# A change to a kernel

A Trainium2 kernel in raw Bass. Each change is traced through the code before it is run; then its result is given, and at the end why.

## The inputs

From the reference program:

~~~python
kernel_name = 'mk_adaln_d1_jaxref_r4_555c22'
~~~

The reference program's inputs, by name, type and shape:

~~~text
L0_attn_x: float32 [4, 512, 512]
L0_attn_Wq: float32 [512, 2048]
L0_attn_bq: float32 [2048]
L0_attn_Wk: float32 [512, 2048]
L0_attn_bk: float32 [2048]
L0_attn_Wv: float32 [512, 2048]
L0_attn_bv: float32 [2048]
L0_attn_Wo: float32 [2048, 512]
L0_attn_bo: float32 [512]
L0_ffn_gate_weight: float32 [8, 512]
L0_ffn_w_gate: float32 [8, 352, 512]
L0_ffn_w_up: float32 [8, 352, 512]
L0_ffn_w_down: float32 [8, 512, 352]
L0_ffn_sw_gate: float32 [704, 512]
L0_ffn_sw_up: float32 [704, 512]
L0_ffn_sw_down: float32 [512, 704]
L0_c: float32 [4, 512]
L0_wmod: float32 [512, 3072]
~~~

## The kernel

This version passes the check below. Parts that the changes do not touch are left out, as marked.

~~~python
from contextlib import ExitStack
import numpy as np
import concourse.bass as bass
from concourse import mybir
F32 = mybir.dt.float32
F32R = mybir.dt.float32r
I32 = mybir.dt.int32
U32 = mybir.dt.uint32
ALU = mybir.AluOpType
ACT = mybir.ActivationFunctionType
AX_X = mybir.AxisListType.X
P = 128
D = 512
DC = D // P
B = 4
T = 512
TT = T // P
NT = B * TT
N = B * T
H = 16
HP = H // 2
HD = H * P
NIT = HP * B
TRI = TT * (TT + 1) // 2 * P
E = 8
F = 352
FC = 3
FK = [P, P, F - 2 * P]
NX = E + 2
WG, WU, WD = 0, DC * F, 2 * DC * F
WE = 2 * DC * F + FC * D
NCH = 4 * NIT
CH = NX * WE // NCH
NSLOT = 2 * NT + E - 1
NB1 = 6
NB2 = NT - NB1
R0 = NT + NB1
Z0 = R0 + NSLOT
NJ = Z0 + NB2
# ... lines 40 to 44 left out
W1 = 2 * W0
# ... lines 46 to 52 left out
GATHER = [t for k in range(NB1) for t in (NB1 + k, k)] + list(range(2 * NB1, NT))
# ... lines 54 to 59 left out
PT_AT = [0, T, 2 * T]
# ... lines 61 to 65 left out
PT_LEN = [T, T, 2 * P]
# ... lines 67 to 109 left out
COEFS = [("iota", NT * E), ("keep", E * NT), ("edges", E * NT), ("one_e", E), ("tiles", NSLOT * E),
         ("lane", P), ("slot_tile", NOH), ("token", NT)]
COEF_AT = {name: sum(w for _, w in COEFS[:i]) for i, (name, _) in enumerate(COEFS)}
COEF_W = sum(w for _, w in COEFS)
def coefficients():
    e, t, j = np.arange(E), np.arange(NT), np.arange(NSLOT)
# ... lines 116 to 125 left out
    flat = np.concatenate([np.asarray(rows[name], np.float32) for name, _ in COEFS])
# ... lines 127 to 129 left out
def adaln_layer(nc, x, wq, bq, wk, bk, wv, bv, wo, bo, gate_t, wexp, c_t, wmod, ident_in, causal_in,
                tri_in, coef_in, out):
    ctx = ExitStack()
    with ctx:
        def sem(name):
            return ctx.enter_context(nc.semaphore(name))
        def sbuf(scope, name, shape, dt=F32):
            return scope.enter_context(nc.sbuf_tensor(name, shape, dt))
        def dram(name, shape, dt=F32):
            return nc.dram_tensor(name, shape, dt, kind="Internal").ap()
        mod_d = dram("mod_rows", (B, 6 * D))
        q_d = dram("q_transposed", (B, H, P, T))
        k_d = dram("keys", (NIT, P, 2, 2, T))
        h_d = dram("h_parts", (2, 2, P, 2, T))
        wx_hi_d = dram("experts_hi", (P, NX * WE))
# ... lines 145 to 150 stand in the diff
        bq_c = sbuf(ctx, "bq_c", [P, H])
        bk_c = sbuf(ctx, "bk_c", [P, H])
        bv_c = sbuf(ctx, "bv_c", [P, H])
        modc = sbuf(ctx, "modc", [P, 2, DC, B])
        bo_b = sbuf(ctx, "bo_b", [P, D])
        acc = sbuf(ctx, "acc", [P, NT, D])
        mh = sbuf(ctx, "minus_half", [P, TT])
        stat = sbuf(ctx, "stat", [P, TT, 6])
# ... lines 159 to 165 left out
        acc_cols = acc[:, :, :].rearrange("p t d -> p (t d)")
        def chunks(at, dims, **sizes):
            width = int(np.prod(list(sizes.values())))
            return acc_cols[:, at:at + width].rearrange(f"p ({dims}) -> p {dims}", **sizes)
# ... lines 170 to 201 left out
        q_out = sbuf(s1, "q_out", [P, 4, T])
# ... lines 203 to 213 left out
        def t_part(j, k, which):
            if j == 1:
                return (h_hi, h_lo)[which][:, (2 * k + 1) * DC:(2 * k + 1) * DC + 2, :]
            at = 6 * which + {3: 0, 4: 2, 2: 4}[j]
# ... lines 218 to 227 left out
        wv_hi = sbuf(s2, "wv_hi", [P, DC, 2 * P], F32R)
# ... lines 229 to 255 left out
        s3 = ExitStack()
        mods = sbuf(s3, "mods", [P, B, 4, D])
        s3a = ExitStack()
        lane_hot = sbuf(s3a, "lane_hot", [P, 2, NT, P], F32R)
        s3a.close()
# ... lines 261 to 268 stand in the diff
        coef = sbuf(s3, "coef", [P, COEF_W])
        gate_s = sbuf(s3, "gate_s", [P, 2, F])
# ... lines 271 to 276 left out
        w_hi = sbuf(s3, "w", [P, W1 + W0 + WE], F32R)
        w_lo = w_hi[:, W0:]
# ... lines 279 to 296 left out
        ids = sbuf(s3, "slot_tokens", [P, NSLOT], U32)
        j_le = sbuf(s3, "j_le", [P, NSLOT, E])
# ... lines 299 to 304 stand in the diff
            a = coef[:, COEF_AT[name]:COEF_AT[name] + width]
            return a.rearrange(*dims[0:1], **dims[1]) if dims else a
        const_ld = sem("const_ld")
# ... lines 308 to 312 left out
        raw_ld = [sem("raw_ld0"), sem("raw_ld1")]
        x0_ld = [sem(f"x0_ld{i}") for i in range(TT)]
# ... lines 315 to 321 stand in the diff
        mod_st = sem("mod_st")
        modt_full = sem("modt_full")
        modc_ok = sem("modc_ok")
        dchain = sem("dve_chain")
# ... lines 326 to 379 left out
        wo_add = sem("wo_add")
# ... lines 381 to 385 left out
        we_ld = [sem(f"shared_ld{k}") for k in range(3)]
        xr_ld = sem("xr_ld")
        x1_scaled = sem("x1_scaled")
        x1_ok = sem("x1_ok")
# ... lines 390 to 396 stand in the diff
        ones_ok = sem("ones_ok")
        w_ld = [sem("w_ld_even"), sem("w_ld_odd")]
        w_ready = sem("w_ready")
        xin_ld = [sem("xin_ld0"), sem("xin_ld1")]
# ... lines 401 to 403 left out
        xt_ok = sem("xt_ok")
        gt_full = sem("gate_full")
        up_full = sem("up_full")
# ... lines 407 to 412 left out
        y_gb = sem("y_gb")
        y_add = sem("y_add")
        y_ev = sem("y_ev")
# ... lines 416 to 432 left out
        out_st = sem("out_st")
        block = ctx.enter_context(nc.Block())
        def wait_apart(eng, *waits):
            waits = [(s, v if isinstance(v, int) else eng.to_reg(v)) for s, v in waits]
# ... lines 437 to 459 left out
        out_t = out.rearrange("(t p) d -> p t d", p=P)
        rows_t = rows_d.rearrange("(t p) d -> p t d", p=P)
# ... lines 462 to 467 left out
            eng.wait_ge(k22_ok, NK)
            eng.wait_ge(mod_ev, MOD_EV[5])
# ... lines 470 to 475 stand in the diff
        def _(sp):
            sp.dma_start(c_in[:, :, :], c_t.rearrange("(c p) b -> p c b", p=P)).then_inc(c_ld, 16)
# ... lines 478 to 504 left out
            def store_q(b, j, s):
                sp.dma_start(q_v[:, b, j, :], q_out[:, s, :]).then_inc(q_st[s], 16)
# ... lines 507 to 509 left out
            def store_h(k):
                sp.wait_ge(hlo_ok, 2 * TT * (k + 1))
                for which, part in enumerate((h_hi, h_lo)):
                    sp.dma_start(h_d[k, which], part[:, (2 * k + 1) * DC:(2 * k + 1) * DC + 2, :].bitcast(F32))                      .then_inc(h_st, 16)
            def load_h(k):
                for which, part in enumerate((h_hi, h_lo)):
                    sp.dma_start(part[:, (2 * k + 1) * DC:(2 * k + 1) * DC + 2, :].bitcast(F32), h_d[k, which])                      .then_inc(h_ld, 16)
# ... lines 517 to 524 left out
            def half(v):
# ... lines 526 to 542 left out
                else:
                    kv = K_NO[v]
                    for k, (done, count, b, h) in enumerate(((k22_ok, kv + 1, b1, 1), (kl_ok, 3 * kv + 1, b0, 0),
                                                             (kl_ok, 3 * kv + 2, b1, 0), (kl_ok, 3 * kv + 3, b0, 1))):
                        e = ring_slot(4 * kv + k)
                        sp.wait_ge(done, count)
# ... lines 549 to 577 left out
            def load_q(p, b):
                sp.dma_start(q_raw[:, :, :], q_v[:, b, :, bass.ds(p * 64, 64)]).then_inc(q_ld, 16)
            def load_k(n, s):
                sp.dma_start(k_both[s][:, :, :, :].bitcast(F32).rearrange("p k h t -> p (k h t)").unsqueeze(1),
                             k_v[:, bass.ds(n, 1), :]).then_inc(k_ld[s], 16)
# ... lines 583 to 587 left out
            def load_mods(b):
                sp.wait_ge(v_full, (NIT - B + b) * 2 + 2)
# ... lines 590 to 595 left out
            def store_h2(b, lo=0, hi=TT):
                sp.wait_ge(h2_ok, b * TT + hi)
                sp.dma_start(rows_t[:, b * TT + lo:b * TT + hi, :], h2[:, lo:hi, :]).then_inc(h2_st, 16)
            def load_xin(m):
                if m >= 2:
                    sp.wait_ge(xt_full, m - 1)
                sp.dma_start(xin[:, m % 2, :].unsqueeze(1), rows_t[:, m % NT:m % NT + 1, :]).then_inc(xin_ld[m % 2], 16)
            def load_shared(k, at, end):
                src = slice(E * WE + at, E * WE + end)
                for w, wx_d in ((w_hi, wx_hi_d), (w_lo, wx_lo_d)):
                    if k == 0:
                        sp.dma_start(w[:, 0:WUA].bitcast(F32).rearrange("p (c n) -> p c n", c=DC)[:, :, 0:F],
                                     wx_d[:, src].rearrange("p (c n) -> p c n", c=DC)).then_inc(we_ld[k], 16)
                    else:
                        to = slice(at + DC * E, end + DC * E)
                        sp.dma_start(w[:, to].bitcast(F32), wx_d[:, src]).then_inc(we_ld[k], 16)
            def step(p, b, first, last):
                n = p * B + b
                tail = b - 1 if isinstance(p, int) and p == HP - 1 else -1
                if tail == 2:
                    sp.wait_ge(wv_ok, HP)
                    sp.wait_ge(q_ok, NIT * 2)
# ... lines 618 to 621 left out
                def load_chunk(q):
                    s = (at + q) % 2
                    sp.dma_start(ch_raw[:, s, :], wexp[:, bass.ds((p * 18 + (at + q)) * CH, CH)]).then_inc(ch_ld[s], 16)
# ... lines 625 to 637 left out
                if b == 1 and not (isinstance(p, int) and p == HP - 1):
                    nxt = (p + 1) * 2 * P
                    sp.wait_ge(wv_ok, p + 1)
                    sp.dma_start(wv_raw[:, :, :], wv_v[:, :, bass.ds(nxt, 2 * P)]).then_inc(wv_ld, 16)
                    sp.wait_ge(wo_ok, p + 1)
                    sp.dma_start(wo_raw[:, :, :], wo_v[:, bass.ds((p + 1) * 2, 2), :]).then_inc(wo_ld, 16)
                def chunk(q):
                    s, to = (at + q) % 2, bass.ds((p * 18 + (at + q)) * CH, CH)
                    sp.wait_ge(ch_ok, p * 18 + (at + q + 1))
                    sp.dma_start(wx_hi_d[:, to], ch_hi[:, s, :].bitcast(F32)).then_inc(ch_st[s], 16)
                    sp.dma_start(wx_lo_d[:, to], ch_lo[:, s, :].bitcast(F32)).then_inc(ch_st[s], 16)
# ... lines 649 to 659 left out
                if last:
                    sp.wait_ge(v_full, (NIT - 1) * 2)
                    store_h2(0, 0, 2)
                    sp.wait_ge(h2_st, 16)
                    load_xin(0)
                    load_xin(1)
                    sp.wait_ge(v_full, NIT * 2)
# ... lines 667 to 673 left out
                    load_xin(2)
                    load_shared(2, WD, WE)
                    load_xin(3)
            walk_steps(sp, step)
            load_mods(3)
            load_xr(3)
            def load_w(e, s):
                sp.dma_start(w_hi[:, s * W1:s * W1 + WE].bitcast(F32), wx_hi_d[:, e * WE:(e + 1) * WE]).then_inc(w_ld[s], 16)
# ... lines 682 to 687 stand in the diff
            load_xin(5)
            half_stored(1, 1)
# ... lines 690 to 710 stand in the diff
            sp.wait_ge(y_full, NT)
            load_w(0, 0)
            for m in range(NT + 4, R0):
                load_xin(m)
            sp.wait_ge(tab_ok, 1)
            def routed(r, k):
                n = r + R0
                nxt = sp.value_load(tab[0:1, 3, bass.ds(r, 1)], min_val=1, max_val=E + 1)
                load = [sp.value_load(tab[0:1, 4 + s, bass.ds(r, 1)], min_val=0, max_val=1) for s in range(2)]
                if not (isinstance(r, int) and r == 0):
                    store_y(r - 1, (k + 1) % 2)
                wait_apart(sp, (y_full, n))
                for s in range(2):
                    with sp.If(load[s]):
                        sp.dma_start(w_hi[:, s * W1:s * W1 + WE].bitcast(F32), wx_hi_d[:, bass.ds(nxt * WE, WE)])\
                          .then_inc(w_ld[s], 16)
                        sp.dma_start(w_lo[:, s * W1:s * W1 + WE].bitcast(F32), wx_lo_d[:, bass.ds(nxt * WE, WE)])\
                          .then_inc(w_ld[s], 16)
# ... lines 729 to 744 stand in the diff
            pool.memset(mh[:, :], -0.5).then_inc(mh_ok, 1)
            pool.wait_ge(mh_ok, 1)
# ... lines 747 to 773 left out
            def run(what, base):
                for k, (raw, hi, lo, waits, done) in enumerate(what):
# ... lines 776 to 778 left out
                    pool.tensor_tensor(lo, raw, hi.bitcast(F32), ALU.subtract).then_inc(done, 1)
            def half(v):
                if v in SUMS:
                    sums(SUMS[v])
                if v in K_NO:
# ... lines 784 to 787 left out
                    for k, src in ((1, e1_s), (2, ct[0]), (3, ct[1])):
# ... lines 789 to 801 left out
            def c_pre(b, tiles=range(TT)):
                for t in tiles:
                    a = acc[:, b * TT + t, :]
                    pool.wait_ge(wo_add, (NIT - B + b) * TT + t + 1)
# ... lines 806 to 836 left out
            def step(p, b, first, last):
# ... lines 838 to 843 left out
                def split(raw, hi, lo, waits, done):
                    run([(raw, hi, lo, waits, done)], k[0])
# ... lines 846 to 849 left out
                def bias_rows(m):
                    for t in range(m * TT, m * TT + TT):
                        pool.tensor_copy(acc[:, t, :], bo_b[:, :]).then_inc(acc_ok, 1)
# ... lines 853 to 903 left out
            pool.wait_ge(wo_add, NIT * TT)
            pool.memset(ones[:, :], 1.0).then_inc(ones_ok, 1)
            def add_y(t, n, s):
                wait_apart(pool, (y_gb, n + 1))
# ... lines 908 to 965 left out
            def weights_ready(r):
# ... lines 967 to 969 left out
                wait_apart(pool, (w_ld[0], loads[0]), (w_ld[1], loads[1]), *own)
# ... lines 971 to 980 left out
            for s in range(2):
                pool.wait_ge(y_st[s], 16 * ((NSLOT + 1 - s) // 2))
            for i, t in enumerate(GATHER):
                if i >= TT:
                    pool.wait_ge(*finished(i - TT))
                if i == 2:
                    pool.wait_ge(y_full, Z0 + 1)
                for c, rows in enumerate((xr, h2)):
                    pool.indirect_dma_start(
                        out=rows[:, i % TT, :], out_offset=None, in_=y_d,
                        in_offset=bass.IndirectOffsetOnAxis(ap=pos_i[:, c, t:t + 1], axis=0),
                        bounds_check=NSLOT * P - 1, oob_is_err=True).then_inc(g_ld[i % TT], 16)
        @block.scalar
        def _(act):
# ... lines 995 to 999 left out
            def hidden(b, i):
# ... lines 1001 to 1004 left out
                src = bank[turned_bank(b, i)]
# ... lines 1006 to 1069 left out
            def half(v):
# ... lines 1071 to 1092 left out
                if kind == "k":
                    for k, (done, src) in enumerate(((C22, g_s), (C11, e1_s), (C12, ct[0]), (C21, ct[1]))):
# ... lines 1095 to 1102 left out
                        act.wait_ge(half_ok, sum_count(v, done))
                        act.activation(ring[e][:, 0, :], src, ACT.Copy).then_inc(kh_ok, 1)
            stage1_order(plain, half)
            stage1_over(act)
            def step(p, b, first, last):
# ... lines 1108 to 1139 left out
                def o_part(h):
                    free = [(wo_full, n * TT)] if h == 0 and not first else []
                    wait_apart(act, *free, (o_full, n * 2 + (h + 1)))
                    act.activation(o_hi[:, h, :], bank[6 + h][:, :], ACT.Identity,
                                   bias=bv_c[:, bass.ds(p * 2 + h, 1)]).then_inc(o_hi_ok, 1)
# ... lines 1145 to 1189 left out
                else:
                    c_rows(0, 3)
                o_part(1)
# ... lines 1193 to 1200 stand in the diff
                    act.wait_ge(h2_st, h2_stored(b - 1))
                act.activation(h2[:, t, :], acc[:, b * TT + t, :], ACT.Identity, scale=rstd[:, t:t + 1],
# ... lines 1203 to 1212 stand in the diff
                act.activation(gate_s[:, s, :], bank[0][:, 0:F], ACT.Silu).then_inc(silu_ok, 1)
                if prev:
                    ht_part(n - 1)
                if nxt:
# ... lines 1217 to 1224 stand in the diff
                act.wait_ge(ht_full, m + 1)
                for f in range(FC):
                    ins = act.activation(ht_hi[0:FK[f], f, :], bank[3][0:FK[f], f * P:(f + 1) * P], ACT.Copy)
                ins.then_inc(ht_hi_ok, 1)
            def y_part(m, s):
                act.wait_ge(y_full, m + 1)
                if not (isinstance(m, int) and m < R0 + 2):
                    act.wait_ge(y_st[s], (m - (R0 + s)) * 8)
                act.activation(y_sb[:, s, :], bank[4 + s][:, :], ACT.Copy).then_inc(y_ev, 1)
            def weigh_first(i):
                act.wait_ge(g_ld[i % TT], 32 * (i // TT + 1))
                act.activation(xr[:, i % TT, :], xr[:, i % TT, :], ACT.Copy,
                               scale=top_w[:, 0, GATHER[i]:GATHER[i] + 1]).then_inc(f_w1, 1)
# ... lines 1238 to 1243 left out
            for n in range(NT):
                job(n, n % 2, "shared" if n else None, n > 0, route=True)
# ... lines 1246 to 1252 left out
            for n in range(NT, R0):
                job(n, n % 2, "shared", True)
# ... lines 1255 to 1267 stand in the diff
            ht_part(NJ - 1)
        @block.tensor
        def _(pe):
            def mm3(dst, terms):
                k, last = 0, 3 * len(terms) - 1
                for sh, sl, mh_, ml in terms:
                    for a, m in ((sh, mh_), (sh, ml), (sl, mh_)):
# ... lines 1275 to 1281 stand in the diff
            MOD_FREE = {3: (mod_ev, 1), 2: (modc_ok, 2), 5: reader(0, 1), 4: (s_exp, 3)}
            def mod_piece(m, w, to):
# ... lines 1284 to 1344 left out
            def half(v):
# ... lines 1346 to 1348 left out
                if v == 0:
                    free = [(mod_ev, 3), (modc_ok, 2)] + [(q_ev, 5 + j) for j in range(4)] + [reader(0, 0)]
                else:
                    free = []
# ... lines 1353 to 1366 left out
                def product(j, ws, ms):
                    if free[j]:
                        pe.wait_ge(*free[j])
# ... lines 1370 to 1411 left out
            def step(p, b, first, last):
# ... lines 1413 to 1432 left out
                def values(t):
                    g, i = t // 2, t % 2
                    if i == 0:
                        pe.wait_ge(wv_ok, p + 1)
                        if not first and g == 1:
                            pe.wait_ge(wo_add, n * TT - 1)
# ... lines 1439 to 1446 left out
                def turn(h):
                    pe.wait_ge(p_ok, n * 6 + (3 * h + 3))
                    for g, blocks in enumerate(PT_GROUPS):
# ... lines 1450 to 1452 left out
                        else:
                            pe.wait_ge(*((v_ok, 1) if first else (wo_add, n * TT)))
# ... lines 1455 to 1460 left out
                def weigh(h):
                    if not first:
                        pe.wait_ge(o_ok, n * 2 + (h - 1))
                    for g, blocks in enumerate(PT_GROUPS):
                        pe.wait_ge(pt_ok, n * 6 + (3 * h + g + 1))
                        pe.wait_ge(v_ok, n * 2 + (1 if g == 0 else 2))
                        for k, at in blocks:
                            w = (TT - k) * P
                            cols = slice(PT_AT[g] + at, PT_AT[g] + at + w)
# ... lines 1470 to 1474 left out
                def project(i):
                    if not first:
                        free = [None, (v_ok, n * 2 + 1), (wo_add, n * TT - 3), (wo_add, n * TT - 2)][i]
# ... lines 1478 to 1517 left out
            def turn_rows(n, s, rows_in):
                pe.wait_ge(*rows_in)
                if not (isinstance(n, int) and n == 0):
                    pe.wait_ge(xt_ok, n)
                for c in range(DC):
                    ins = pe.transpose(bank[2][:, c * P:(c + 1) * P], xin[:, s, c * P:(c + 1) * P], ident[:, :])
                ins.then_inc(xt_full, 1)
# ... lines 1525 to 1543 stand in the diff
                if isinstance(wofs, int):
                    return slice(wofs + at, wofs + at + width)
                return bass.ds(wofs + at, width)
            def turn_mid(m, s):
                pe.wait_ge(mid_ok, m + 1)
                if not (isinstance(m, int) and m == 0):
# ... lines 1550 to 1554 left out
            def down(m, s, wofs, free, at=WD):
                pe.wait_ge(ht_ok, m + 1)
                if free:
                    pe.wait_ge(*free)
                mm3(bank[4 + s][:, :],
                    [(ht_hi[0:FK[f], f, :], ht_lo[0:FK[f], f, :], w_hi[0:FK[f], wcol(wofs, at + f * D, D)],
                      w_lo[0:FK[f], wcol(wofs, at + f * D, D)]) for f in range(FC)]).then_inc(y_full, 1)
            def job(n, s, wofs, prev_ofs, route=False, prev=True, nxt=True, free=None, up_ld=None, prev_at=WD,
                    gathered=False, amid=None, ahead=None):
                half(n, s, wofs, 0, route)
                if up_ld:
                    pe.wait_ge(*up_ld)
                if prev:
                    turn_mid(n - 1, 1 - s)
                half(n, s, wofs, 1, route)
                if amid:
                    amid()
                if nxt:
                    turn_rows(n + 1, 1 - s, loaded(n + 1, 1 - s, gathered))
                if ahead:
                    ahead()
                if prev:
                    down(n - 1, 1 - s, prev_ofs, free, prev_at)
            def last_out(i, h):
                for k, (a, w) in enumerate(((o_hi, wo_hi), (o_hi, wo_lo), (o_lo, wo_hi))):
                    ins = pe.matmul(bank[out_banks(NIT - 1)[i]][:, :], a[:, h, i * P:(i + 1) * P], w[:, h, :],
# ... lines 1581 to 1584 left out
            pe.wait_ge(o_ok, NIT * 2 - 1)
            for i in range(3):
                last_out(i, 0)
            pe.wait_ge(o_ok, NIT * 2)
# ... lines 1589 to 1593 left out
            pe.wait_ge(we_ld[0], 32)
            half(0, 0, 0, 0, True)
            pe.wait_ge(we_ld[1], 32)
            half(0, 0, 0, 1, True)
            pe.wait_ge(wo_add, NIT * TT)
            job(1, 1, 0, 0, route=True, free=(we_ld[2], 32), prev_at=WDA)
            job(2, 0, 0, 0, route=True, prev_at=WDA)
            job(3, 1, 0, 0, route=True, free=(y_gb, 1), prev_at=WDA)
# ... lines 1602 to 1607 stand in the diff
                for t in range(NT):
                    if t % (NT // 2) == 0:
                        pe.wait_ge(lane_hot_ok, c * 2 + t // (NT // 2) + 1)
# ... lines 1611 to 1614 left out
            job(NT, 0, W1, 0, free=(y_gb, NT - 2), prev_at=WDA)
# ... lines 1616 to 1621 left out
            for n in range(NT + 1, R0):
                job(n, n % 2, W1, W1, free=(y_gb, n - 2),
                    amid=(lambda: slot_tokens(TOKENS_AT.index(n))) if n in TOKENS_AT else None)
            pe.wait_ge(tab_ok, 1)
            def read(row, r, most):
                return pe.value_load(tab[0:1, row, bass.ds(r, 1)], min_val=0, max_val=most)
            def offset(r):
                return read(0, r, 1) * W1
            at = [offset(0)]
            def next_offset(r):
                if r < NSLOT:
                    at.append(offset(r))
            for r in range(NSLOT):
# ... lines 1635 to 1646 stand in the diff
        def _(dve):
            dc = [0]
            def link(ins):
                dc[0] += 1
                ins.then_inc(dchain, 1)
                dve.wait_ge(dchain, dc[0])
            def mod_piece(m, src):
                dve.wait_ge(mod_ev, MOD_EV["raw5"])
                dve.wait_ge(mod_st, 16 * (MOD_ORDER.index(m) - 2))
                link(dve.tensor_scalar(mod_a, src, -1.0, None, ALU.mult))
                link(dve.tensor_tensor(mod_a, mod_a, src, ALU.max))
                link(dve.tensor_scalar(mod_a, mod_a, 0.25, None, ALU.max))
                link(dve.tensor_scalar(mod_s, src, 0.0, 2.0, ALU.is_ge, ALU.mult))
                dve.scalar_tensor_tensor(out=mod_row[m], in0=mod_s, scalar=-1.0, in1=mod_a,
                                         op0=ALU.add, op1=ALU.mult).then_inc(mod_ev, 1)
            def stats(b):
                if b:
                    dve.wait_ge(x_ld[b - 1], 16)
                for i in range(TT):
                    if b == 0:
                        dve.wait_ge(x0_ld[i], 16)
                    ins = dve.bn_stats(stat[:, i, :], xs[b][:, i, :])
                link(ins)
                for i in range(TT):
                    ins = dve.bn_aggr(ln_mv[:, b, i, :], stat[:, i, :])
# ... lines 1672 to 1684 left out
            def hidden(b, i):
# ... lines 1686 to 1688 left out
                src = bank[turned_bank(b, i)]
                for c in range(DC):
                    ins = dve.tensor_scalar(hr[:, b % 2, c, i * P:(i + 1) * P], src[:, c * P:(c + 1) * P],
                                            modc[:, 1, c, b:b + 1], modc[:, 0, c, b:b + 1], ALU.mult, ALU.add)
                ins.then_inc(hf_d, 1)
            def h_low(b, i):
                dve.wait_ge(hhi_ok, b * TT + (i + 1))
                to = (slice(None), slice(b * DC, (b + 1) * DC), slice(i * P, (i + 1) * P))
# ... lines 1697 to 1716 left out
                dve.tensor_tensor(nat[1][s], raw[i % 2], nat[0][s].bitcast(F32), ALU.subtract).then_inc(ul_ok, 1)
            def sums_low(i):
# ... lines 1719 to 1725 stand in the diff
            cols = modc[:, :, :, :].rearrange("p m c b -> p m (c b)")
            for m in range(2):
                dve.tensor_scalar(cols[:, m, :], bank[7][:, m * DC * B:(m + 1) * DC * B], float(m), None,
# ... lines 1729 to 1746 left out
            def half(v):
# ... lines 1748 to 1752 left out
                if kind == "q":
                    d11, d12, d21, d22 = (q_out[:, k, :] for k in range(4))
                else:
                    d11, d12, d21, d22 = e1_s, ct[0], ct[1], g_s
                def free(slot):
                    if kind == "q":
                        dve.wait_ge(q_st[slot], 16 * Q_NO[v])
                def total(dst, src, bias_, part):
                    dve.scalar_tensor_tensor(out=dst, in0=src, scalar=bias_, in1=part, op0=ALU.add, op1=ALU.add)                        .then_inc(half_ok, 1)
# ... lines 1762 to 1830 left out
            def low(dst, src, hi, bias, done):
                if bias is None:
                    dve.tensor_tensor(dst, src, hi.bitcast(F32), ALU.subtract).then_inc(done, 1)
                else:
                    dve.scalar_tensor_tensor(out=dst, in0=src, scalar=bias, in1=hi.bitcast(F32),
                                             op0=ALU.add, op1=ALU.subtract).then_inc(done, 1)
            def step(p, b, first, last):
                n = p * B + b
                def maxima(i, m):
# ... lines 1840 to 1856 left out
                    cols = slice(rows[0], rows[-1] + 1)
                    dve.tensor_scalar(neg_max[:, h, cols], row_max[:, h, cols], -SCALE, None,
                                      ALU.mult).then_inc(s_neg, 1)
                def invert(i, m):
                    h, rows = i // 3, S_PARTS[i % 3]
                    dve.wait_ge(s_exp, m * 6 + (i + 1))
                    cols = slice(rows[0], rows[-1] + 1)
                    dve.reciprocal(row_inv[:, h, cols], row_sum[:, h, cols]).then_inc(inv_ok, 1)
# ... lines 1865 to 1868 left out
                def pt_part(h, g):
                    dve.wait_ge(pt_hi_ok, n * 6 + (3 * h + g + 1))
                    cols = slice(PT_AT[g], PT_AT[g] + PT_LEN[g])
# ... lines 1872 to 1941 left out
            def add_out(m, b, i):
                dve.wait_ge(wo_full, m * TT + (i + 1))
                t = b * TT + i
                src = bank[out_banks(m)[i]]
# ... lines 1946 to 1954 stand in the diff
                    ins = dve.bn_aggr(mv[:, t, :], stat[:, t, :])
                link(ins)
# ... lines 1957 to 1962 left out
            def xt_part(n, s):
                dve.wait_ge(xt_hi_ok, n + 1)
                low(xt_lo[:, s], bank[2][:, :].rearrange("p (c n) -> p c n", c=DC), xt_hi[:, s], None, xt_ok)
# ... lines 1966 to 1972 left out
            def gb_row(b):
                return mods[:, bass.ds(b, 1), 3, :]
            def y_part(m, s, b):
                dve.wait_ge(y_full, m + 1)
                if not (isinstance(m, int) and m < 2):
                    dve.wait_ge(y_add, m - 1)
                dve.tensor_tensor(y_sb[:, s, :].unsqueeze(1), bank[4 + s][:, :].unsqueeze(1),
                                  gb_row(b), ALU.mult).then_inc(y_gb, 1)
            def job(n, s, prev, nxt, b_prev=None, after_xt=None, after_mid=None, after_ht=None):
                if prev:
                    ht_part(n - 1)
                if after_ht:
                    after_ht()
                dve.wait_ge(up_full, n + 1)
                dve.wait_ge(silu_ok, n + 1)
                if not (isinstance(n, int) and n < 2):
                    dve.wait_ge(ht_full, n - 1)
                dve.tensor_tensor(h_mid[:, s, :], gate_s[:, s, :], bank[1][:, 0:F], ALU.mult).then_inc(mid_ok, 1)
                if after_mid:
                    after_mid()
                if nxt:
                    xt_part(n + 1, 1 - s)
                if after_xt:
                    after_xt()
                if prev == "shared":
                    y_part(n - 1, 1 - s, b_prev)
# ... lines 1999 to 2100 left out
            def slot_tokens():
                dve.wait_ge(ids_full, 1)
                dve.tensor_copy(ids[:, :], bank[6][:, 0:NSLOT]).then_inc(ids_ok, 1)
# ... lines 2104 to 2114 left out
            def table():
# ... lines 2116 to 2118 left out
                link(dve.tensor_tensor(j_f[:, 4, 1:], count, j_f[:, 0, 0:NSLOT], ALU.subtract))
# ... lines 2120 to 2157 left out
            shared_job(NT + 4, tokens, halves)
            shared_job(NT + 5)
            weights()
# ... lines 2161 to 2167 stand in the diff
                dve.wait_ge(f_w1, i + 1)
                link(dve.scalar_tensor_tensor(out=a, in0=a, scalar=top_w[:, 1, t:t + 1], in1=xr[:, i % TT, :],
                                              op0=ALU.mult, op1=ALU.add))
            def add_last(i):
                a = h2[:, i % TT, :]
                k = GATHER[i] - NB1
                dve.wait_ge(y_full, Z0 + k + 1)
                dve.tensor_tensor(a, a, bank[4 + (Z0 + k) % 2][:, :], ALU.add).then_inc(y_gb, 1)
                dve.wait_ge(y_gb, R0 + k + 1)
            def finish_tile(i):
                a = h2[:, i % TT, :]
                t = GATHER[i]
                link(dve.tensor_tensor(a, a, mods[:, t // TT, 3, :], ALU.mult))
                dve.tensor_tensor(acc[:, t, :], acc[:, t, :], a, ALU.add).then_inc(f_ok, 1)
            def both(i):
                combine(i)
                if GATHER[i] >= NB1:
                    add_last(i)
# ... lines 2186 to 2192 stand in the diff
            job(NJ - 1, (NJ - 1) % 2, "routed", False)
            a, gb = h2[:, (NT - 1) % TT, :], mods[:, B - 1, 3, :]
            combine(NT - 1)
            link(dve.tensor_tensor(a, a, gb, ALU.mult))
            link(dve.tensor_tensor(acc[:, NT - 1, :], acc[:, NT - 1, :], a, ALU.add))
            ht_part(NJ - 1)
            both(NT - 2)
            dve.wait_ge(y_full, NJ)
            link(dve.tensor_tensor(a, bank[4 + (NJ - 1) % 2][:, :], gb, ALU.mult))
            dve.tensor_tensor(acc[:, NT - 1, :], acc[:, NT - 1, :], a, ALU.add).then_inc(f_ok, 1)
def _experts(w_gate, w_up, w_down, sw_gate, sw_up, sw_down):
    out = np.zeros((P, NX, WE), w_gate.dtype)
    for e in range(NX):
        if e < E:
            g, u, d = w_gate[e], w_up[e], w_down[e]
        else:
            part = slice((e - E) * F, (e - E + 1) * F)
            g, u, d = sw_gate[part], sw_up[part], sw_down[:, part]
        for at, w in ((WG, g), (WU, u)):
# ... lines 2212 to 2215 left out
    return out.reshape(P, NX * WE)
# ... lines 2217 to 2243 left out
~~~

## The check

Each version is built for the chip and then run in the instruction-level simulator with its race detector on. The run must end, and the outputs must be finite and agree with the reference within bounds. A version can fail by a data race, a semaphore race, a deadlock, NaN or inf, wrong values, a read of memory that it has not written, or a refusal by the build. The simulator fills memory that was never written with NaN and refuses most reads of bytes that still belong to an earlier tile. The race detector takes semaphore waits and drains, with what follows from them, as order. Queue order serves between TensorE's matmuls and transposes, except in the row-tile case below; on another engine it does not order a compute instruction's write after an earlier compute instruction's read, whatever the distance. It also counts as data races, when nothing orders them, two engines on one PSUM bank and 32-partition quadrant, reads included; two matmuls from different row tiles of one tiling mode into one bank and quadrant; and two Pool instructions in which different Q7 cores both read or both write the same 16 partitions, the cores being counted from each operand's start partition. A wait on an engine's compute instruction covers its earlier compute instructions. Most reads of SBUF or PSUM bytes last written under another tensor's name are refused, padding included.

## Change 1, to the kernel above

~~~diff
--- before.py
+++ after.py
@@ -145,6 +145,7 @@
         wx_lo_d = dram("experts_lo", (P, NX * WE))
         rows_d = dram("ffn_rows", (N, D))
         y_d = dram("slot_results", (NSLOT * P, D))
+        xt_d = dram("turned_rows", (NB2, P, 2 * D))
         bank = [ctx.enter_context(nc.psum_tensor(f"bank{i}", [P, T], F32)) for i in range(8)]
         ident = sbuf(ctx, "ident", [P, P])
         causal = sbuf(ctx, "causal", [P, P])
@@ -261,8 +262,8 @@
         xr = sbuf(s3, "xr", [P, TT, D])
         h2 = sbuf(s3, "h2", [P, TT, D])
         xin = sbuf(s3, "xin", [P, 2, D])
-        xt_hi = sbuf(s3, "xt_hi", [P, 2, DC, P], F32R)
-        xt_lo = sbuf(s3, "xt_lo", [P, 2, DC, P], F32R)
+        xt = sbuf(s3, "xt", [P, 2, 2, DC, P], F32R)
+        xt_hi, xt_lo = (xt[:, :, which, :, :] for which in range(2))
         y_sb = sbuf(s3, "y_sb", [P, 2, D])
         g_raw = sbuf(s3, "g_raw", [P, DC, E])
         tri = sbuf(s3, "tri", [P, P])
@@ -299,6 +300,7 @@
         j_f = sbuf(s3, "j_f", [P, 6, NSLOT + 1])
         j_u = sbuf(s3, "j_u", [P, 3, NSLOT], U32)
         tab = sbuf(s3, "tab", [P, 6, NSLOT], I32)
+        xt_third = sbuf(s3, "xt_third", [P, 2, DC, P], F32R)
         s3.close()
         g_hi, g_lo = (w[:, 0:WUA].rearrange("p (c n) -> p c n", c=DC)[:, :, F:WGA] for w in (w_hi, w_lo))
         def cf(name, width, *dims):
@@ -315,7 +317,7 @@
         x_ld = [sem(f"x_ld{b}") for b in range(1, B)]
         wq0_hi_ok = sem("wq0_hi_ok")
         wq0_ok = sem("wq0_ok")
-        idle_ok = sem("idle_tile_ok")
+        xt_ld = [sem("xt_ld_third_slot")]
         silu_c = sem("silu_c")
         mod_full = sem("mod_full")
         mod_ev = sem("mod_ev")
@@ -390,7 +392,7 @@
         c_var = sem("c_var")
         c_seed = sem("c_seed")
         c_scaled = sem("c_scaled_rows")
-        c_stat = sem("c_stat")
+        xt_st = sem("xt_stored")
         h2_ok = sem("h2_ok")
         h2_st = sem("h2_st")
         g_ok = sem("g_ok")
@@ -470,6 +472,14 @@
         def reader(v, k):
             return ((e1_ok, v + 1) if k == 0 else
                     (half_ok, sum_count(v, (None, G_SUM, W_SUM, C22, C11, C12, C21)[k])))
+        def xt_slot(n, s):
+            return 2 - (n - Z0) % 3 if isinstance(n, int) and n >= Z0 else s
+        def xt_of(n, s):
+            k = xt_slot(n, s)
+            return xt[:, k] if k < 2 else xt_third[:, :, :, :]
+        def loaded_xt(m):
+            k = xt_slot(m, 0)
+            return (xin_ld + xt_ld)[k], (0 if k == 2 else R0 * 8) + (m - Z0) // 3 * 16 + 16
         def finished(i):
             return f_ok, i + 1
         @block.sync
@@ -682,6 +692,13 @@
                 sp.dma_start(w_lo[:, s * W1:s * W1 + WE].bitcast(F32), wx_lo_d[:, e * WE:(e + 1) * WE]).then_inc(w_ld[s], 16)
             def half_stored(b, k):
                 store_h2(b, 2 * k, 2 * k + 2)
+            def load_second(k):
+                cols = slice(k * (WE // 4), (k + 1) * (WE // 4))
+                src = slice((E + 1) * WE + cols.start, (E + 1) * WE + cols.stop)
+                done = w_ld[1] if k == 3 else we_ld[k]
+                sp.wait_ge(wo_add, NIT * TT)
+                for w, wx_d in ((w_hi, wx_hi_d), (w_lo, wx_lo_d)):
+                    sp.dma_start(w[:, W1 + cols.start:W1 + cols.stop].bitcast(F32), wx_d[:, src]).then_inc(done, 16)
             half_stored(1, 0)
             sp.wait_ge(h2_st, h2_stored(1) - 16)
             load_xin(4)
@@ -690,21 +707,23 @@
             sp.wait_ge(h2_st, h2_stored(1))
             load_xin(6)
             load_xin(7)
+            load_second(0)
             half_stored(2, 0)
             sp.wait_ge(h2_st, h2_stored(2) - 16)
             load_xin(8)
             load_xin(9)
+            load_second(1)
             half_stored(2, 1)
             sp.wait_ge(h2_st, h2_stored(2))
             load_xin(10)
             load_xin(11)
+            load_second(2)
             half_stored(3, 0)
             sp.wait_ge(h2_st, h2_stored(3) - 16)
             load_xin(12)
             load_xin(13)
+            load_second(3)
             half_stored(3, 1)
-            sp.wait_ge(wo_add, NIT * TT)
-            load_w(E + 1, 1)
             sp.wait_ge(h2_st, h2_stored(3))
             for m in range(14, NT + 4):
                 load_xin(m)
@@ -729,16 +748,34 @@
             def store_y(r, s):
                 sp.wait_ge(y_ev, r + 1)
                 sp.dma_start(y_t[:, bass.ds(r, 1), :], y_sb[:, s, :].unsqueeze(1)).then_inc(y_st[s], 16)
+            def load_xt(m):
+                sp.wait_ge(up_full, m - 2)
+                sem_, _ = loaded_xt(m)
+                sp.dma_start(xt_of(m, 0).bitcast(F32).rearrange("p w c n -> p (w c n)"), xt_d[m - Z0])\
+                  .then_inc(sem_, 16)
+            def store_out(i):
+                sp.wait_ge(*finished(i))
+                sp.dma_start(out_t[:, GATHER[i], :], acc[:, GATHER[i], :]).then_inc(out_st, 16)
+            sp.wait_ge(xt_st, 16 * NB2)
+            sp.dma_start(xt_of(Z0, 0).bitcast(F32).rearrange("p w c n -> p (w c n)"), xt_d[0]).then_inc(loaded_xt(Z0)[0], 16)
             routed(0, 0)
             routed(1, 1)
             with sp.Fori(1, NSLOT // 2) as j:
                 for k in range(2):
                     routed(j * 2 + k, k)
+            load_xt(Z0 + 1)
             routed(NSLOT - 1, 0)
+            load_xt(Z0 + 2)
             store_y(NSLOT - 1, 0)
-            for i, t in enumerate(GATHER):
-                sp.wait_ge(*finished(i))
-                sp.dma_start(out_t[:, t, :], acc[:, t, :]).then_inc(out_st, 16)
+            load_xt(Z0 + 3)
+            load_xt(Z0 + 4)
+            for k in range(2, NB2 - 1):
+                if Z0 + k + 3 < NJ:
+                    load_xt(Z0 + k + 3)
+                store_out(2 * k - 4)
+                store_out(2 * k - 3)
+            for i in range(2 * NB2 - 6, NT):
+                store_out(i)
             sp.wait_ge(out_st, 16 * NT)
         @block.gpsimd
         def _(pool):
@@ -1193,8 +1230,8 @@
                 if not last:
                     exps(1, n + 1)
                     normalise(0, n + 1)
-            def load_xin(m, s, tile):
-                act.dma_start(xin[:, s, :].unsqueeze(1), rows_t[:, bass.ds(tile, 1), :]).then_inc(xin_ld[s], 16)
+            def store_xt(n, s):
+                act.dma_start(xt_d[n - NB1], xt[:, s].bitcast(F32).rearrange("p w c n -> p (w c n)")).then_inc(xt_st, 16)
             def c_rows(b, t):
                 act.wait_ge(c_seed, (b + 1) * C_SEED)
                 if b:
@@ -1203,10 +1240,12 @@
                                bias=nt1[:, t:t + 1]).then_inc(c_xa, 1)
             def xt_part(n, s):
                 act.wait_ge(xt_full, n + 1)
+                if isinstance(n, int) and NB1 + 2 <= n < NT + 2:
+                    act.wait_ge(xt_st, 16 * (n - 1 - NB1))
                 act.activation(xt_hi[:, s], bank[2][:, :].rearrange("p (c n) -> p c n", c=DC), ACT.Copy)\
                    .then_inc(xt_hi_ok, 1)
             walk_steps(act, step)
-            def job(n, s, prev, nxt, tile=None, route=False):
+            def job(n, s, prev, nxt, route=False):
                 act.wait_ge(gt_full, n + 1)
                 if route:
                     act.activation(lg[:, bass.ds(n, 1), :], bank[0][:, F:WGA].unsqueeze(1), ACT.Copy).then_inc(lg_ok, 1)
@@ -1217,8 +1256,8 @@
                     if not (isinstance(n, int) and n == 0):
                         act.wait_ge(up_full, n)
                     xt_part(n + 1, 1 - s)
-                if tile is not None:
-                    load_xin(n + 3, 1 - s, tile)
+                if isinstance(n, int) and NB1 <= n < NT:
+                    store_xt(n, s)
                 if prev == "routed":
                     y_part(n - 1, 1 - s)
             def ht_part(m):
@@ -1255,13 +1294,11 @@
             job(R0, 0, "shared", True)
             act.wait_ge(y_add, R0)
             job(R0 + 1, 1, "routed", True)
-            for n in range(R0 + 2, Z0 - 3):
-                job(n, n % 2, "routed", True)
-            for n in range(Z0 - 3, Z0):
-                job(n, n % 2, "routed", True, NB1 + n + 3 - Z0)
+            for n in range(R0 + 2, Z0):
+                job(n, n % 2, "routed", n + 1 < Z0)
             for n in range(Z0, NJ):
                 k = n - Z0
-                job(n, n % 2, "routed" if k == 0 else "shared", n + 1 < NJ, NB1 + k + 3 if n + 3 < NJ else None)
+                job(n, n % 2, "routed" if k == 0 else "shared", False)
                 if k >= 2:
                     weigh_first(2 * k - 4)
                     weigh_first(2 * k - 3)
@@ -1275,7 +1312,7 @@
                         ins = pe.matmul(dst, a, m, start=(k == 0), stop=(k == last))
                         k += 1
                 return ins
-            pe.wait_ge(idle_ok, 1)
+            pe.wait_ge(dchain, 1)
             for _ in range(4):
                 pe.matmul(bank[5][:, :], q_out[:, 0, 0:P], q_out[:, 0, :], start=True, stop=True)
             pe.wait_ge(silu_c, 1)
@@ -1525,19 +1562,17 @@
             def loaded(m, s, gathered):
                 if gathered or isinstance(m, int) and R0 <= m < Z0:
                     return xg_ld[s], (m - R0 - s) * 8 + 16
-                if isinstance(m, int) and m >= Z0:
-                    return xin_ld[s], R0 * 8 + (m - Z0) // 2 * 16 + 16
                 return xin_ld[s], (m - s) * 8 + 16
             walk_steps(pe, step)
             def half(n, s, wofs, which, route):
                 if which == 0:
-                    pe.wait_ge(xt_ok, n + 1)
+                    pe.wait_ge(*(loaded_xt(n) if isinstance(n, int) and n >= Z0 else (xt_ok, n + 1)))
                 if not (isinstance(n, int) and n == 0):
                     pe.wait_ge((silu_ok, mid_ok)[which], n)
                 at = (WG, WUA if route else WU)[which]
                 width = WGA if route and which == 0 else F
                 mm3(bank[which][:, 0:width],
-                    [(xt_hi[:, s, c, :], xt_lo[:, s, c, :], w_hi[:, wcol(wofs, at + c * width, width)],
+                    [(xt_of(n, s)[:, 0, c, :], xt_of(n, s)[:, 1, c, :], w_hi[:, wcol(wofs, at + c * width, width)],
                       w_lo[:, wcol(wofs, at + c * width, width)]) for c in range(DC)])\
                     .then_inc((gt_full, up_full)[which], 1)
             def wcol(wofs, at, width):
@@ -1602,6 +1637,8 @@
             with pe.Fori(2, NT // 2) as j:
                 for k in range(2):
                     job(j * 2 + k, k, 0, 0, route=True, free=(y_gb, j * 2 + (k - 2)), prev_at=WDA)
+            for k in range(3):
+                pe.wait_ge(we_ld[k], 64)
             pe.wait_ge(w_ld[1], 32)
             def slot_tokens(c):
                 pe.wait_ge(tile_hot_ok, c + 1)
@@ -1635,12 +1672,12 @@
                 n = r + R0
                 pe.wait_ge(w_ready, r + 1)
                 job(n, r % 2, at[r], at[r - 1] if r else W1, free=(y_gb, n - 2) if r < 3 else (y_ev, r - 2),
-                    gathered=r + 1 < NSLOT, ahead=lambda: next_offset(r + 1))
+                    nxt=r + 1 < NSLOT, gathered=r + 1 < NSLOT, ahead=lambda: next_offset(r + 1))
             pe.wait_ge(w_ld[0], 32 * (E // 2 + 1))
-            job(Z0, 1, 0, at[NSLOT - 1], free=(y_ev, NSLOT - 2))
+            job(Z0, 1, 0, at[NSLOT - 1], nxt=False, free=(y_ev, NSLOT - 2))
             for n in range(Z0 + 1, NJ):
                 k = n - Z0
-                job(n, n % 2, 0, 0, nxt=n + 1 < NJ, free=(y_ev, NSLOT + k - 2) if k < 3 else (y_gb, R0 + k - 2))
+                job(n, n % 2, 0, 0, nxt=False, free=(y_ev, NSLOT + k - 2) if k < 3 else (y_gb, R0 + k - 2))
             turn_mid(NJ - 1, (NJ - 1) % 2)
             down(NJ - 1, (NJ - 1) % 2, 0, (y_gb, R0 + NB2 - 2))
         @block.vector
@@ -1719,7 +1756,8 @@
                 s = (i + 1) % 2
                 dve.wait_ge(uh_ok, 2 * i + 2)
                 dve.tensor_tensor(s_w[1][s], s_raw, s_w[0][s].bitcast(F32), ALU.subtract).then_inc(ul_ok, 1)
-            dve.memset(q_out[:, 0, :], 0.0).then_inc(idle_ok, 1)
+            dve.memset(q_out[:, 0, :], 0.0).then_inc(dchain, 1)
+            dc[0] += 1
             stats(0)
             normalise(0)
             dve.wait_ge(modt_full, 1)
@@ -1946,9 +1984,8 @@
                 dve.tensor_tensor(acc[:, t, :], acc[:, t, :], src[:, :], ALU.add).then_inc(wo_add, 1)
             def c_stats(b, t):
                 dve.wait_ge(x1_ok, b + 1)
-                dve.bn_stats(stat[:, t, :], acc[:, b * TT + t, :]).then_inc(c_stat, 1)
+                link(dve.bn_stats(stat[:, t, :], acc[:, b * TT + t, :]))
             def c_moments(b):
-                dve.wait_ge(c_stat, b * TT + TT)
                 if b:
                     dve.wait_ge(c_seed, b * C_SEED)
                 for t in range(TT):
@@ -2161,7 +2198,7 @@
             job(R0, 0, "shared", True, b_prev=(R0 - 1 - NT) // TT)
             job(R0 + 1, 1, "routed", True)
             for n in range(R0 + 2, Z0):
-                job(n, n % 2, "routed", True)
+                job(n, n % 2, "routed", n + 1 < Z0)
             def combine(i):
                 a = h2[:, i % TT, :]
                 t = GATHER[i]
@@ -2186,7 +2223,7 @@
                 finish_tile(i)
             for n in range(Z0, NJ - 1):
                 k = n - Z0
-                job(n, n % 2, "routed", True)
+                job(n, n % 2, "routed", False)
                 if k >= 2:
                     both(2 * k - 4)
                     both(2 * k - 3)
~~~

### Trace

1. Hunks in order.
- `xt_d` DRAM [10,P,1024] added.
- `xt_hi`, `xt_lo` become views of one `xt` [P,2,2,DC,P].
- `xt_third`, 4096 B per partition, added.
- `idle_ok` and `c_stat` removed; `xt_ld`, `xt_st` added.
- Helpers `xt_slot`, `xt_of`, `loaded_xt` added.
- `load_second(k)` loads the second shared half into w slot 1 in quarters on `we_ld[0..2]` and `w_ld[1]`.
- SP gains `load_xt` and `store_out`, and waits on `xt_st`.
- ACT: `store_xt` replaces `load_xin`, `xt_part` gains a wait, the last turns disappear.
- PE reads through `xt_of`, waits on `we_ld` at 64 and does no turning from Z0.
- DVE: the memset and `c_stats` go onto `dchain`; `nxt` is false from job Z0-1.

2. Constants: NT=16, NB1=6, NB2=10, R0=22, NSLOT=39, Z0=61, NJ=71. Jobs 61..70 redo tiles 6..15, so `xt_d[n - NB1]` and `xt_d[m - Z0]` name the same tiles, 0..9.

3. Operand shapes. `xt[:, s]` is [P,2,4,128], flattened to 1024 F32 values, equal to 2*D. `xt_of(n, s)[:, 0, c, :]` is [P,128], as before. The F32R tile is filled by DMA through `.bitcast(F32)`, as the weights are. With a loop value n, `xt_slot` returns the Python `s`, so the third tensor is never chosen there.

4. Is tile n complete when `store_xt(n, s)` reads it? ACT has passed `act.wait_ge(gt_full, n + 1)`. PE's half 0 first waited `xt_ok` at n+1, and DVE's low part waited on `xt_hi_ok`. Both parts have therefore landed, through a chain that leaves ACT and comes back.

5. Is the slot overwritten while its store is in flight? `xt_part(8)` runs in job 7, when only the store of tile 6 has been issued; its wait is 16*(8-1-6)=16. `xt_part(12)` waits 80, with tiles 6..10 issued. `xt_part(17)` runs in job 16 and waits 160 for all ten. Every wait asks for the full count of what was issued, so no partial increments of a later store can meet it. DVE's write of `xt_lo` follows via `xt_hi_ok`. The range `NB1 + 2 <= n < NT + 2` is exactly the reuses.

6. SP waits `xt_st` at 160 before reading `xt_d`, so the DRAM write and read are ordered. The first load goes to `xt_third`. Its bytes may have held walk-stage tensors, but SP has by then passed `y_full` at 16 and `tab_ok`, well after PE's `wo_add` wait at NIT*TT. PE reads it after `xt_ld` reaches 16.

7. Slots from Z0: 61→2, 62→1, 63→0, 64→2, 65→1, ..., 70→2. `load_xt(62)` waits `up_full` 60, so job 59 is done; that is r=37, the last reader of slot 1. `load_xt(63)` waits 61, and job 60 was the last reader of slot 0. `load_xt(64)` waits 62, after job 61 read the third slot. In general m waits for job m-3, its slot's last user. `up_full` comes from the second half, the last read of the tile.

8. Could an engine still write slot 0 or 1 after that? ACT and DVE pass `n + 1 < Z0`, PE passes `r + 1 < NSLOT`; the last turned tile is 60. All three agree, so no engine waits for a missing turn.

9. Semaphore values. `load_xin` for m=0..21 gives each `xin_ld` 11*16=176=R0*8. `loaded_xt(62)` asks 192 on `xin_ld[1]`; `loaded_xt(63)` 192 on `xin_ld[0]`; 65 asks 208; 70 asks (9//3)*16+16=64 on `xt_ld`. Each next load on a semaphore is issued after an `up_full` that follows PE's previous wait on it. No two increments compete.

10. SP order at the end: can it block PE? After the loop, `load_xt(62)` needs job 59's half, which precedes the `down(58)` already waited for. Then come `routed(38)`, `load_xt(63)`, the last `store_y`, and tiles 64 and 65. At k=2, tile 66 is issued before outputs 0 and 1. Those come from DVE after job 63, with `add_last(0)` needing `y_full` 62 from PE job 62. At k=6, tile 70 waits job 67; k=7 and 8 load nothing. PE always holds tiles ahead of the outputs awaited. Outputs 0..13 leave in the loop and 14, 15 after it; DVE finishes 14 before 15. No cycle.

11. Waits lost with the removed turns include ACT's `up_full` wait, and DVE's `xt_hi_ok`. Does `gate_s[s]` lose protection? ACT's write in job n follows `gt_full` n+1, and PE's preceding half(n-1,1) waited `mid_ok` n-1, after DVE read job n-2's gate. `h_mid` keeps `ht_full`. `ht_hi` is rewritten after `ht_full` m+1, which follows `down(m-1)` on PE. These remain closed.

12. `load_second`: WE=4352, quarters of 1088, covering all columns in hi and lo. Could its increments meet PE's earlier `we_ld` waits at 32? Before `load_second(0)` SP ran `load_xin(7)`, which waits `xt_full` 6; that is `turn_rows(5)` in PE job 4. PE's waits on `we_ld[0]`, `[1]` and, in job 1, `[2]` are behind it. Totals become 64, which PE awaits before job NT, plus `w_ld[1]` 32.

13. Is slot 1 free that early? `wo_add` at NIT*TT is still waited, and job 4 follows PE's own wait on it, so SP cannot hang there. The shared first half stays below W1. The unprinted chunk lines hold the `ch_st` waits; no such wait lay between the old and new positions.

14. `dchain`: memset gives 1 and `dc[0] += 1` keeps later links right; PE's wait at 1 is met by the first DVE increment, in FIFO order. `c_stats` now waits for each `bn_stats`, which covers the removed `c_stat` wait. `c_moments` already links, so static counting holds. Unprinted lines might name `c_stat` or `idle_ok`; nothing printed does.

15. Space grows 4096 B; the total cannot be formed from printed lines. Semaphore count is unchanged at two out, two in.

16. No fault follows from the printed lines. The riskiest access is the DMA into `xt` slots 0 and 1 after the routed jobs; `sp.wait_ge(up_full, m - 2)` closes it, and the store side is closed by the `xt_st` wait. The remaining doubt is SBUF space and unseen lines. The forecast is a pass.

Verdict before the run: it passes the check (chance of passing: 86 in 100).

### Result

The version passed the check. It also gave the right result on a Trainium2 chip.

## Why change 1 passed

A near version failed with a data race:

~~~text
RaceCondition: Single-core race (core 0)
WRITE(coef) without proper synchronization with prior op READ(wv_hi) which is PE instruction #5741, but this WRITE is only synchronized with PE instructions through #5716. The current op is SDMA packets on HWDGE queue of SP (qSPDynamicHW) engines 0,1,2,3,4,5,6,7,8,9,10,11,12,13,14,15 (#646 on engine 0).
Prior Instruction I-8434 :  PE Matmult out=[dt.float32@bank1_set+256:[[512, 128], [1, 256]]] in=[dt.float32r@wv_hi_set:[[1024, 128], [1, 256]], dt.float32r@h_lo_set+4480:[[8192, 128], [1, 128]]] start_tensor_calc=False stop_tensor_calc=False tile_size=(128, 128) tile_position=(0, 0) 
[cut]
~~~

From that version to this one (the hunks that bear on the fault; 3 others are left out):

~~~diff
--- before.py
+++ after.py
@@ -263,5 +263,5 @@
         h2 = sbuf(s3, "h2", [P, TT, D])
         xin = sbuf(s3, "xin", [P, 2, D])
-        xt = sbuf(s3, "xt", [P, 3, 2, DC, P], F32R)
+        xt = sbuf(s3, "xt", [P, 2, 2, DC, P], F32R)
         xt_hi, xt_lo = (xt[:, :, which, :, :] for which in range(2))
         y_sb = sbuf(s3, "y_sb", [P, 2, D])
@@ -301,4 +301,5 @@
         j_u = sbuf(s3, "j_u", [P, 3, NSLOT], U32)
         tab = sbuf(s3, "tab", [P, 6, NSLOT], I32)
+        xt_third = sbuf(s3, "xt_third", [P, 2, DC, P], F32R)
         s3.close()
         g_hi, g_lo = (w[:, 0:WUA].rearrange("p (c n) -> p c n", c=DC)[:, :, F:WGA] for w in (w_hi, w_lo))
@@ -754,5 +758,5 @@
                 sp.dma_start(out_t[:, GATHER[i], :], acc[:, GATHER[i], :]).then_inc(out_st, 16)
             sp.wait_ge(xt_st, 16 * NB2)
-            sp.dma_start(xt[:, 2].bitcast(F32).rearrange("p w c n -> p (w c n)"), xt_d[0]).then_inc(loaded_xt(Z0)[0], 16)
+            sp.dma_start(xt_of(Z0, 0).bitcast(F32).rearrange("p w c n -> p (w c n)"), xt_d[0]).then_inc(loaded_xt(Z0)[0], 16)
             routed(0, 0)
             routed(1, 1)
~~~

The change could most easily have broken through SBUF addresses, not through the new waits. The SBUF tensors of scope `s3` reuse bytes of earlier scopes, and some are filled while the walk is still running. The old `xt_hi` and `xt_lo` took 2·4·128·4 = 4096 B each per partition. The new `xt` of `[P, 2, 2, DC, P]` takes 8192 B, so `y_sb`, `g_raw`, `tri`, `coef` and what follows keep their offsets. The third slot, another 4096 B, is declared last, after `tab`, and moves nothing in `s3`.

In the near version `xt` was `[P, 3, 2, DC, P]`, 12288 B. Every later `s3` tensor moved up 4096 B. The message names the result: SP's DMA writes `coef` where PE still reads `wv_hi`, instruction #5741, while the write is synchronised only through #5716. The waits of that load fitted the old neighbours. The load's own lines are not printed, so that part is likely.

`xt_third` may lie on old bytes too, but its first write comes after `sp.wait_ge(xt_st, 16 * NB2)`, itself behind SP's `y_full` and `wo_add` waits. The rule is the checker's: a write needs order, by semaphore waits or drains, after another engine's earlier read of the same bytes, whatever the tensors' names. It comes from the message; the offsets come from the code.

The trace in hindsight. The forecast was right. Steps 5, 7 and 9 decided the new traffic: waits of 16, 80 and 160 on `xt_st`, the slot order 2, 1, 0, and the values 192, 208 and 64 all recount. Step 6 closed the third slot's own bytes. Step 15 stopped at "Space grows 4096 B" and never asked whether tensors declared after `xt` move, which is where the near version broke. Step 13 leaned on the left-out `W0` lines and "unprinted chunk lines"; step 14 left open unseen uses of `c_stat` or `idle_ok`. The pass settles the doubt about space and about those names; the chip run gave the right result.

To carry over. When a tensor in a reused SBUF scope is merged or enlarged, add up its bytes and see which tensors declared after it move: their early loads may land on bytes an earlier scope's tensor is still being read from. An addition declared last leaves the others in place, and then, against the earlier scopes' tensors, only its own first write needs checking.
